# A change to a kernel

A Trainium2 kernel in raw Bass. Each change is traced through the code before it is run; then its result is given, and at the end why.

## The inputs

From the reference program:

~~~python
kernel_name = 'mk_vit_tower_d1_tok_img512_r4_1c4fde'
~~~

The reference program's inputs, by name, type and shape:

~~~text
x: float32 [8, 512, 64, 2]
L0_tok_w1: float32 [64, 8]
L0_tok_w2: float32 [64, 8]
L0_tok_w3: float32 [64, 64]
L0_tok_w4: float32 [64, 8]
L0_tok_w5: float32 [64, 8]
L0_tok_w6: float32 [64, 64]
L0_tok_w7: float32 [64, 8]
L0_tok_w8: float32 [64, 8]
L0_tok_w9: float32 [64, 64]
L0_tok_w10: float32 [64, 8]
L0_tok_w11: float32 [64, 8]
L0_tok_w12: float32 [64, 64]
L0_tok_alpha: float32 [1]
L0_tok_gamma: float32 [1]
L0_attn_norm_g: float32 [128]
L0_attn_norm_b: float32 [128]
L0_attn_W_in: float32 [256, 128]
L0_attn_W_res: float32 [256, 256]
L0_attn_A: float32 [256]
L0_attn_W_B: float32 [256, 128]
L0_attn_w_delta: float32 [128]
L0_attn_b_delta: float32 []
L0_attn_ro_g: float32 [256]
L0_attn_ro_b: float32 [256]
L0_attn_W_ro: float32 [128, 256]
L0_attn_b_ro: float32 [128]
L0_attn_W_gate: float32 [128, 128]
L0_attn_b_gate: float32 [128]
L0_ffn_Wa: float32 [3, 160, 160]
L0_ffn_ba: float32 [3, 160]
L0_ffn_Ws: float32 [3, 160, 160]
L0_ffn_bs: float32 [3, 160]
~~~

## The kernel

This version passes the check below. Parts that the changes do not touch are left out, as marked.

~~~python
from contextlib import ExitStack
import numpy as np
import concourse.bass as bass
from concourse import mybir
F32 = mybir.dt.float32
F16 = mybir.dt.float16
BF16 = mybir.dt.bfloat16
I32 = mybir.dt.int32
ALU = mybir.AluOpType
ACT = mybir.ActivationFunctionType
AX_X = mybir.AxisListType.X
B, L, C = 8, 512, 64
D = C // 8
P = 128
NA = 4
NQ = L // P
NT = NQ * B
H = 256
NH = H // P
# ... lines 20 to 22 left out
AHEAD = 9
ROW = P // NA
STACK = 3
PV = C + 2
# ... lines 27 to 31 left out
MATS = COLS_AT + 3 * NH + 3
# ... lines 33 to 41 left out
def build(nc, x, w_wall, w_mats, w_rows, out):
    ctx = ExitStack()
    with ctx:
        def sb(name, shape, dt=F32):
            return ctx.enter_context(nc.sbuf_tensor(name, shape, dt))
        def sem(name):
            return ctx.enter_context(nc.semaphore(name))
# ... lines 49 to 53 left out
        mats = sb("mats", [P, MATS])
        res_raw = mats[:, 0:NH * H]
        in_raw = mats[:, 512:768]
        b_raw = mats[:, 768:1024]
        ro_raw = mats[:, 1024:1280].rearrange("p (m k) -> p m k", m=NH)
        gate_t = mats[:, GATE_AT:GATE_AT + P + 1]
        a_cols, ro_g_cols, ro_b_cols = (mats[:, COLS_AT + n * NH:COLS_AT + n * NH + NH] for n in range(3))
        cols = mats[:, COLS_AT + 3 * NH:COLS_AT + 3 * NH + 3]
# ... lines 62 to 73 left out
        b_t = sb("b_t", [P, H])
# ... lines 75 to 83 left out
        SSM_LEN = NH * (NQ + 1) * B * P
        keep = sb("keep", [P, SSM_LEN + 2 * P])
        values = keep[:, 0:B * NQ * NA * VW // 2].bitcast(F16).rearrange("p (n a w) -> p n a w", a=NA, w=VW)
        q_stack = keep[:, B * NQ * NA * VW // 2:B * NQ * NA * VW // 2 + B * L // 2].bitcast(F16).rearrange("p (b l) -> p b l", b=B)
# ... lines 88 to 118 left out
        x_hat = sb("x_hat", [P, P])
        x_hat_t = sb("x_hat_t", [P, P])
        gate_pre = sb("gate_pre", [P, P])
        h_all = sb("h_all", [P, NT, P])
        gate_all = sb("gate_all", [P, NT, P])
# ... lines 124 to 131 stand in the diff
        kp_hi = kp[:, :].bitcast(BF16).rearrange("p (m b two) -> p m b two", m=NH, two=2)[:, :, :, 1]
        kp_lo = sb("kp_lo", [P, NH * B], F16)
        carry_id = sb("carry_id", [P, P], F16)
        carry_id_top = sb("carry_id_top", [P, P], BF16)
        keep_row = sb("keep_row", [P, P])
        delta = sb("delta", [P, NT])
        sp_tmp = sb("sp_tmp", [P, 3, NT])
# ... lines 139 to 146 left out
        ssm = keep[:, 0:SSM_LEN].rearrange("p (m q n) -> p m q n", m=NH, q=NQ + 1)
# ... lines 148 to 152 left out
        PS = ctx.enter_context(nc.psum_tensor("PS", [P, 8, 512], F32))
        PRE = [PS[:, i, :].rearrange("p (r m t b) -> p r m t b", r=REGIONS, m=NH, b=B) for i in range(2)]
        X = [PS[:, 2 + a, :] for a in range(NA)]
        TURNED16 = X[0].bitcast(F16)[:, 0:P]
        OUT = PS[:, 6, 0:NA * PV].rearrange("p (a w) -> p a w", a=NA)
# ... lines 158 to 163 stand in the diff
        x_loaded = [sem(f"x_loaded_{b}") for b in range(B)]
        const_ready = sem("const_ready")
        ballast_ready = sem("ballast_ready")
        bounds_turned = sem("bounds_turned")
        bounds_spread = sem("bounds_spread")
# ... lines 169 to 178 left out
        b_t_ready = sem("b_t_ready")
# ... lines 180 to 215 left out
        xn_ready = sem("xn_ready")
        gated = sem("gated")
        gate_raw = sem("gate_raw")
# ... lines 219 to 226 left out
        sigma_ready = sem("sigma_ready")
        sigma_half = sem("sigma_half")
        sp_step = sem("sp_step")
        sp_ready = sem("sp_ready")
        k_cols_free = sem("k_cols_free")
# ... lines 232 to 238 stand in the diff
        r_mean_ready = sem("r_mean_ready")
        r_squared = sem("r_squared")
        r_var_ready = sem("r_var_ready")
        r_dev_ready = sem("r_dev_ready")
        readout_scaled = sem("readout_scaled")
# ... lines 244 to 262 left out
        FREE, TWO_FREE, FOUR_FREE, EIGHT_FREE, ROWS_FREE = 1, 2, 4, 8, NH * B
# ... lines 264 to 267 left out
        def tiles_at(work, p, newest):
            for lag in range(3):
                j = newest - lag
                if 0 <= j < NT:
                    work(p + STEPS * lag, j)
        def of_a(p, first, step):
            a = (p - first) // step
            return a if 0 <= a < NA and p == first + a * step else None
# ... lines 276 to 279 left out
        def over_border(j):
            return j >= AHEAD and (j - AHEAD) % REGIONS == REGIONS - 1
        def half_q(c):
            return c // 2
        FIRST_DECAY = NT - AHEAD + 1
        FIRST_READ = FIRST_DECAY + 1
        LAGS = 5
        IN_SCAN = (BODIES - FIRST_READ) * 4
        FULL = NT - B
        SPLIT = NT - B + B // 2
# ... lines 290 to 295 stand in the diff
        def gate_of(j):
            return gate_all[:, j, :] if j < FULL else gate_last[:, j - FULL, :]
        sums_last = [one[:, FULL:NT, :] for one in (h_all, gate_all)]
        def last_quarter(j):
            pair, late = (j - FULL) % (B // 2), (j - FULL) // (B // 2)
            return pair * 2 * P + late * P
        def fed_for(j):
            return (j // 4 if j < FULL else 2 * (NQ - 1) + (j - FULL) // 2 if j < SPLIT else 2 * NQ - 1) * 8 + 8
        def body_readouts(readout, t, i):
            n = (i - FIRST_READ) * 4 + t // 4
            active = range(LAGS) if not isinstance(i, int) else range(min(LAGS, n + 1))
            readout(t % 4, n, (t // 4) % 2, active)
        def rest_of_readouts(readout):
            for n in range(IN_SCAN, NT + LAGS - 1):
                for u in range(4):
                    readout(u, n, n % 2, range(max(0, n - NT + 1), LAGS), alone=True)
# ... lines 312 to 317 left out
        block = ctx.enter_context(nc.Block())
        @block.sync
        def _(sp):
            sp.dma_start(wall[:, :], w_wall).then_inc(wall_loaded, 16)
            for b in range(B):
# ... lines 323 to 328 stand in the diff
                    sp.dma_start(h_last[rows_to, half * B // 2:half * B // 2 + B // 2, :],
                                 h_all[rows_from, FULL + side:NT:2, :]).then_inc(halves_moved, 16)
            sp.wait_ge(gate_scaled, NT)
            for half in range(2):
                for side in range(2):
                    rows_to, rows_from = (slice(n * HALF, n * HALF + HALF) for n in (side, half))
                    sp.dma_start(gate_last[rows_to, half * B // 2:half * B // 2 + B // 2, :],
                                 gate_all[rows_from, FULL + side:NT:2, :]).then_inc(halves_moved, 16)
            for j in range(0, FULL):
                sp.wait_ge(r_out, j + 1)
                sp.dma_start(out_v[:, tile_q(j):tile_q(j) + 1, j % B:j % B + 1, :], gate_all[:, j:j + 1, :]).then_inc(out_done, 16)
            for j in range(FULL, NT):
                sp.wait_ge(r_out, j + 1)
                pair = (j - FULL) % (B // 2)
                first = L - P + (j - FULL) // (B // 2) * HALF
                for side in range(2):
                    sp.dma_start(out[2 * pair + side, first:first + HALF, :], gate_last[side * HALF:side * HALF + HALF, j - FULL, :]
                                 ).then_inc(out_done, 16)
            sp.wait_ge(out_done, 16 * (NT + B))
        @block.gpsimd
        def _(pool):
            g = nc.gpsimd
            for one in start_free:
                pool.sem_inc(one, FREE)
            for two in start_two_free:
                pool.sem_inc(two, TWO_FREE)
            for eight in (read_piece, ssm_done):
                pool.sem_inc(eight, EIGHT_FREE)
# ... lines 357 to 371 left out
            g.memset(xn[:, :, 0:1], 0.0)
# ... lines 373 to 377 left out
            def root(first, last, n):
                pool.wait_ge(sc_step, n)
                g.tensor_tensor(s_two[:, first:last], s_col[:, first:last], minus_half[:, :].to_broadcast([P, last - first]), ALU.pow
# ... lines 381 to 390 left out
            def gate_scale(j):
                pool.wait_ge(norm_ready, j + 1)
                if j > 1:
                    pool.wait_ge(gate_raw, j - 1)
# ... lines 395 to 397 left out
            def work(p, j):
                i = j + p // STEPS - AHEAD
# ... lines 400 to 405 left out
            def mixes():
                pool.wait_ge(mix_made, 1)
                pool.wait_ge(scaled, 2)
                for b in range(B):
                    last = g.tensor_scalar(mix_s[:, b, :], mix[:, :], inv_s[:, b:b + 1], None, ALU.mult)
                last.then_inc(mix_ready, 1)
# ... lines 412 to 419 left out
            for j in range(AHEAD - 1):
# ... lines 421 to 424 left out
            for i in range(FIRST_DECAY):
                for p in range(STEPS):
                    tiles_at(work, p, i + AHEAD)
            def readout(u, n, e, active, alone=False):
                def blend_ends(j):
# ... lines 430 to 437 left out
                    g.tensor_tensor(now, r_base, r_diff, ALU.add).then_inc(h2_ready, 1)
                if 3 in active and u == 0 and n <= IN_SCAN:
                    blend_ends(n - 3)
                if 1 in active and u == 2:
                    j = n - 1
                    pool.wait_ge(r_squared, 2 * j + 2)
                    g.tensor_tensor(r_var[:, :], r_ss[:, 1 - e, :], r_eps[:, :], ALU.add).then_inc(r_var_ready, 1)
# ... lines 445 to 448 left out
                if 3 in active and u == 2:
# ... lines 450 to 454 left out
                    g.tensor_tensor(ln_small[:, s, 0:1], ln_mv[:, s, 1:2], eps_col[:, :], ALU.add).then_inc(ln_var_ready, 1)
# ... lines 456 to 462 left out
                if 2 in active and u == 3 and not alone:
# ... lines 464 to 470 left out
                    g.tensor_tensor(r_base, r_act[:, e, 1, :], now, ALU.add).then_inc(r_base_ready, 1)
            pool.wait_ge(h_ready, NT)
            pool.wait_ge(gate_scaled, NT)
# ... lines 474 to 481 left out
        def _(act):
            a_ = nc.scalar
            act.dma_start(mats[:, :], w_mats).then_inc(mats_loaded, 16)
            act.dma_start(rows[:, :], w_rows.to_broadcast([P, ROWS])).then_inc(rows_loaded, 16)
            act.preload_act_table(ACT.Exp)
            def square(b):
                act.wait_ge(x_loaded[b], 16)
                a_.activation(h_all[:, b * NQ:b * NQ + NQ, :].rearrange("p n c -> p (n c)"), x_t[:, b, :], ACT.Square, accum_out=energy[:, b:b + 1]).then_inc(squared, 1)
            def evacuate(b, k):
# ... lines 491 to 493 left out
                if k < 2:
                    if b > 0:
                        act.wait_ge(stacked, n - 3)
                    a_.activation(rounded[:, k, :], PS[:, n % 2, :], ACT.Identity, scale=sign_s[:, k, b:b + 1],
                                  bias=k_bias[:, b:b + 1] if k else 0.0).then_inc(rounded_ready, 1)
                else:
                    if n == 2:
                        act.wait_ge(const_ready, 3)
                    v1 = values[:, b * NQ + 2 * (k - 2):b * NQ + 2 * (k - 2) + 2, :, 0:C].rearrange("p n a c -> p (n a) c")
                    a_.activation(v1, PS[:, n % 2, :].rearrange("p (a c) -> p a c", c=C), ACT.Identity, scale=s_col[:, b:b + 1]
# ... lines 504 to 508 left out
            def weights_of(j, a):
# ... lines 510 to 513 left out
                a_.activation(prob[:, a, :], X[a], ACT.Exp, scale=e_of[j % B])
            def high_part(j, a):
                if j > 0:
                    act.wait_ge(pv_done, (j - 1) * NA + a + 1)
                a_.activation(prob_hi[:, a, :], X[a], ACT.Exp, scale=e_of[j % B]).then_inc(prob_ready, 1)
            def heads(j):
                act.wait_ge(coef_ready, j + 1)
                for k in range(2):
                    last = a_.activation(o_mul[:, k, :], OUT[:, 2 * k, 0:C], ACT.Copy, scale=coef[:, 2 * k:2 * k + 1])
                last.then_inc(o_ready, 1)
            def hat_taken(j):
# ... lines 525 to 528 left out
                a_.activation(x_hat_t[:, :], MISC[:, 0:P], ACT.Copy).then_inc(hat_copied, 1)
                a_.activation(xn[:, b, 1 + q * P:1 + q * P + P], MISC[:, 0:P], ACT.Identity, scale=cols[:, 0:1], bias=cols[:, 1:2]
                              ).then_inc(xn_ready, 1)
            def gate_tanh(j):
                act.wait_ge(gate_raw, j + 1)
                a_.activation(gate_all[:, j, :], gate_pre[:, :], ACT.Tanh, scale=0.5).then_inc(gate_ready, 1)
            def gate_half(j):
                act.wait_ge(gate_ready, j + 1)
                a_.activation(gate_all[:, j, :], gate_all[:, j, :], ACT.Identity, scale=0.5, bias=half_col[:, :]).then_inc(gate_scaled, 1)
            def work(p, j):
                a = of_a(p, 8, 2)
                if a is not None:
                    weights_of(j, a)
                a = of_a(p, 9, 2)
                if a is not None:
# ... lines 544 to 546 left out
                if p == (30 if j == NT - 1 else hat_slot(33, j)) and j >= AHEAD - 1:
                    gate_tanh(j)
                if p == (31 if j == NT - 1 else hat_slot(36, j)) and j >= AHEAD - 1:
                    gate_half(j)
            def scan(t, i, r):
                act.wait_ge(pre_ready, i * STEPS + (t + 1))
                pre = PRE[t % 2][:, r, :, t // 2, :]
                a_.activation(y16[:, :].rearrange("p (m b) -> p m b", m=NH), pre, ACT.Tanh, scale=back).then_inc(y16_ready, 1)
                a_.activation(ys[:, :, bass.ds(i * STEPS + (1 + t), 1)].rearrange("p (m b) o -> p m (b o)", m=NH), pre,
                              ACT.Tanh, scale=back).then_inc(acted, 1)
                a_.activation(kp[:, :].rearrange("p (m b) -> p m b", m=NH), pre, ACT.Copy, scale=keep_scale
# ... lines 558 to 567 left out
            for j in range(AHEAD - 1):
# ... lines 569 to 594 left out
            for p in range(8, STEPS):
                work(p, AHEAD - 1)
                if p == 13:
                    gate_tanh(AHEAD - 2)
            act.wait_ge(wt_ready, 2)
            back = act.alloc_register("back")
# ... lines 601 to 611 stand in the diff
                    tiles_at(work, t, i + AHEAD)
            def decay(n):
                c, m = n // 2, n % 2
                act.wait_ge(spread, 4 * c + 4)
                a_.activation(ssm[:, m, 1 + c // 2, (c % 2) * 4 * P:(c % 2) * 4 * P + 4 * P], PS[:, 2 + c % 4, :], ACT.Exp,
                              scale=a_cols[:, m:m + 1]).then_inc(decayed, 1)
            def readout(u, n, e, active, alone=False):
                def norm(j, s):
# ... lines 620 to 622 left out
                    a_.activation(gate_of(j),
                                  h_of(j), ACT.Identity,
                                  scale=ln_small[:, s, 0:1], bias=ln_small[:, s, 2:3]).then_inc(r_out, 1)
                def gelu(j):
                    act.wait_ge(readout_scaled, j + 1 + TWO_FREE)
                    act.wait_ge(h2_ready, j - 1 + TWO_FREE)
                    a_.activation(r_act[:, e, :, :], r_pre[:, e, :, :], ACT.Gelu).then_inc(r_gelu, 1)
                def mean_of(j, r, e):
                    act.wait_ge(read_piece, j * 4 + 2 * r + 2 + EIGHT_FREE)
                    a_.activation(r_mean[:, e, r:r + 1], PS[:, read_banks(j, e) + r, 3 * P:3 * P + 1], ACT.Copy).then_inc(r_mean_ready, 1)
                def spread_of(j, r, e):
# ... lines 634 to 636 left out
                    pairs = PS[:, read_banks(j, e) + r, 0:NH * P].rearrange("p (m n) -> p m n", m=NH)
                    a_.activation(r_sq, pairs, ACT.Square, bias=r_mean[:, e, r:r + 1], accum_out=r_ss[:, e, r:r + 1]
# ... lines 639 to 647 left out
                    mean_of(n, 0, e)
                if 4 in active and u == 3:
                    norm(n - 4, e)
            act.wait_ge(sp_step, 4)
            a_.activation(sp_tmp[:, 0, FULL:NT], sp_tmp[:, 0, FULL:NT], ACT.Exp, scale=-1.0).then_inc(sp_ready, 1)
# ... lines 653 to 658 stand in the diff
            for i in range(FIRST_READ, BODIES):
                for t in range(STEPS):
                    scan(t, i, i % REGIONS)
                    if i == FIRST_READ and t < 2:
                        decay(STEPS - 2 + t)
                    if i == FIRST_READ and t == 2:
# ... lines 665 to 668 left out
        def _(dve):
# ... lines 670 to 675 left out
            def patterns():
# ... lines 677 to 679 left out
                for k, (row, size) in enumerate(((STACK + 2 * D, D), (STACK + D, D), (0, STACK - 1), (STACK - 1, 1))):
                    v.reduce_sum(picked[:, k, :], at[:, :, row:row + size], AX_X)
                seq(v.tensor_scalar(picks[:, 0, 0, 0:1], ident[:, 0:1], 1.0, None, ALU.mult))
                seq(v.reduce_sum(pat[:, :], picked[:, :, :], AX_X))
                v.tensor_scalar(sign[:, :], pat[:, 0:2], 2.0, -1.0, ALU.mult, ALU.add)
# ... lines 685 to 694 left out
            def squared_scales(first, last, group):
                dve.wait_ge(energy_summed, group + 1)
                v.tensor_scalar(s_col[:, first:last], MISC[:, first:last], col_max[:, :], 4.0, ALU.mult, ALU.max).then_inc(sc_step, 1)
            def scales(first, last, group):
                size = last - first
                at = slice(first, last)
# ... lines 701 to 710 left out
                v.scalar_tensor_tensor(k_bias[:, at], up[:, at], -1.0, shift_pat[:, :].to_broadcast([P, size]), ALU.mult, ALU.add)
                v.scalar_tensor_tensor(e_col[:, at], inv_s[:, at], float(D) ** -0.5, inv_s[:, at], ALU.mult, ALU.mult
                                       ).then_inc(scaled, 1)
            def stack(b, k):
                n_ = b * 4 + k
                dve.wait_ge(rounded_ready, n_ + 1)
                if k < 2:
                    out_, exact = (q_stack, k_stack)[k][:, b, :], pick_s[:, k, b:b + 1]
                    v.scalar_tensor_tensor(out_, PS[:, n_ % 2, :], exact, rounded[:, k, :], ALU.mult, ALU.subtract).then_inc(stacked, 1)
                else:
                    vals = values[:, b * NQ + 2 * (k - 2):b * NQ + 2 * (k - 2) + 2, :, :].rearrange("p n a w -> p (n a) w")
                    v.scalar_tensor_tensor(vals[:, :, PV:VW], PS[:, n_ % 2, :].rearrange("p (a c) -> p a c", c=C), s_col[:, b:b + 1],
# ... lines 723 to 726 left out
            def row_bounds():
# ... lines 728 to 731 left out
                v.scalar_tensor_tensor(setup[:, 18:19], setup[:, 20:21], NORM_MAX, setup[:, 21:22], ALU.mult, ALU.add
# ... lines 733 to 738 left out
            def input_rows(t, i):
                if (t, i) == (9, 0):
                    v.tensor_scalar(inv_a[:, :], a_row, 1e-8, None, ALU.add).then_inc(inv_a_step, 1)
# ... lines 742 to 746 left out
                if (t, i) == (6, 3):
                    dve.wait_ge(inv_a_step, 5)
                    v.scalar_tensor_tensor(b_t[:, :], b_raw, -1.0, inv_a[:, :], ALU.mult, ALU.mult).then_inc(b_t_ready, 1)
            def readout_gains():
                for m in range(NH):
                    last = v.tensor_scalar(ro_s[:, m, :], ro_raw[:, m, :], ro_g_cols[:, m:m + 1], float(H) ** 0.5, ALU.mult, ALU.mult)
                last.then_inc(ro_scaled, 1)
# ... lines 754 to 794 left out
            def readout_weights():
# ... lines 796 to 800 left out
                v.tensor_tensor(ro_row[:, :], PS[:, 0, P:2 * P], b_ro_row, ALU.add).then_inc(wt_ready, 1)
# ... lines 802 to 824 left out
            def queries(j):
                b, q = j % B, j // B
                dve.wait_ge(shift_turned, j + 1)
                v.tensor_tensor(q_tile[:, :], TURNED16, q_stack[:, b, q * P:q * P + P], ALU.add).then_inc(q_ready, 1)
# ... lines 829 to 832 left out
            def head_sums(j):
                dve.wait_ge(o_ready, j + 1)
                for k in range(2):
                    last = v.scalar_tensor_tensor(h_all[:, j, k * C:k * C + C], OUT[:, 2 * k + 1, 0:C], coef[:, 2 * k + 1:2 * k + 2],
                                                  o_mul[:, k, :], ALU.mult, ALU.add)
                last.then_inc(h_ready, 1)
            def moments(j):
# ... lines 840 to 848 left out
                v.tensor_scalar(small[:, sl, 1:2], mean_var[:, sl, 1:2], EPS, None, ALU.add).then_inc(stat_ready, 1)
# ... lines 850 to 856 left out
            def hat_copy(j):
# ... lines 858 to 860 left out
                v.tensor_copy(x_hat_t[:, :], MISC[:, 0:P]).then_inc(hat_copied, 1)
            def normed(j):
                b, q = j % B, j // B
                v.tensor_scalar(xn[:, b, 1 + q * P:1 + q * P + P], MISC[:, 0:P], cols[:, 0:1], cols[:, 1:2], ALU.mult, ALU.add).then_inc(xn_ready, 1)
            def difference(j):
                b, q = j % B, j // B
                now, last = (xn[:, b, 1 + q * P - back:1 + q * P - back + P] for back in range(2))
                dst = xd[:, :].rearrange("p (q t b) -> p q t b", q=2, b=B)
                dve.wait_ge(xn_ready, j + 1)
                v.scalar_tensor_tensor(dst[:, q % 2, :, b], last, -KEEP, now, ALU.mult, ALU.add).then_inc(xd_ready, 1)
            def gate_in(j):
# ... lines 872 to 876 left out
                v.scalar_tensor_tensor(gate_pre[:, :], MISC[:, 0:P], small[:, j % 2, 4:5], b_gate_row, ALU.mult, ALU.add
                                       ).then_inc(gate_raw, 1)
# ... lines 879 to 918 left out
            def softplus_step(k, cols, step, exp_ready):
# ... lines 920 to 924 left out
                if k == 0:
                    one = v.tensor_scalar(z, z, setup[:, 12:13], None, ALU.add)
                elif k == 1:
                    one = v.tensor_scalar(square, z, -1.0, None, ALU.mult)
                elif k == 2:
                    one = v.tensor_scalar(delta[:, cols], z, 0.0, None, ALU.max)
                elif k == 3:
                    one = v.tensor_tensor(small_exp, z, square, ALU.max)
                elif k == 4:
                    one = v.tensor_scalar(square, small_exp, 2.0, None, ALU.add)
                elif k == 5:
                    one = v.reciprocal(square, square)
                elif k == 6:
                    one = v.tensor_tensor(ratio, small_exp, square, ALU.mult)
                elif k == 7:
                    one = v.tensor_tensor(square, ratio, ratio, ALU.mult)
                elif k == 8:
                    one = v.tensor_scalar(series, square, 1.0 / 15, None, ALU.mult)
                elif k < 15:
                    one = v.scalar_tensor_tensor(series, series, 1.0 / (2 * (15 - k) + 1), square, ALU.add, ALU.mult)
                elif k == 15:
                    one = v.scalar_tensor_tensor(series, series, 1.0, ratio, ALU.add, ALU.mult)
                else:
                    one = v.scalar_tensor_tensor(delta[:, cols], series, 2.0, delta[:, cols], ALU.mult, ALU.add)
                one.then_inc(step, 1)
            def softplus_first(t, i):
# ... lines 951 to 953 left out
                if (t, i) == (5, 16):
                    dve.wait_ge(gate_raw, FULL)
# ... lines 956 to 959 left out
            def softplus(t, i):
# ... lines 961 to 963 left out
                if (t, i) == (14, FIRST_DECAY - 1):
                    dve.wait_ge(gate_raw, NT)
# ... lines 966 to 972 left out
            def sigma_row(m, j, at, size, done):
                col = tile_q(j) * P + at
                row = ys[:, bass.ds(m * B + j % B, 1), bass.ds(col + 1, size)].rearrange("p o n -> p (o n)")
                v.tensor_tensor_scan(row, keep_row[:, 0:size], row, ys[:, bass.ds(m * B + j % B, 1), bass.ds(col, 1)]
                                     .rearrange("p o n -> p (o n)"), ALU.mult, ALU.add).then_inc(done, 1)
# ... lines 978 to 1005 left out
            def last_sums(n, at, size, done):
# ... lines 1007 to 1009 left out
                first = raw[:, 0:1] if at == 0 else dst[:, (at - 1) // HALF, (at - 1) % HALF:(at - 1) % HALF + 1]
                v.tensor_tensor_scan(dst[:, at // HALF, at % HALF:at % HALF + size], keep_row[:, 0:size], raw[:, 1 + at:1 + at + size], first,
                                     ALU.mult, ALU.add).then_inc(done, 1)
            def half(n):
                dve.wait_ge(sigma_ready, (FULL - B + n // NH) * NH + NH + ROWS_FREE)
                last_sums(n, 0, HALF, sigma_half)
            def third(n):
                dve.wait_ge(sigma_half, n + 1)
                last_sums(n, HALF, THIRD, sigma_third)
# ... lines 1019 to 1040 left out
            for j in range(AHEAD - 1):
# ... lines 1042 to 1083 left out
            hat(AHEAD - 2)
            hat_copy(AHEAD - 2)
            normed(AHEAD - 2)
            difference(AHEAD - 2)
            readout_weights()
            gate_in(AHEAD - 2)
            for a in range(NA - 1):
                low_part(AHEAD - 1, a)
            for i in range(FIRST_DECAY):
                for t in range(STEPS):
# ... lines 1094 to 1096 left out
                    tiles_at(work, t, i + AHEAD)
# ... lines 1098 to 1102 left out
            def scale_reads(j, r, e):
                dve.wait_ge(r_dev_ready, j + 1 + FREE)
                dve.wait_ge(r_gelu, j - 1 + TWO_FREE)
                return v.scalar_tensor_tensor(r_pre[:, e, r, :], PS[:, read_banks(j, e) + r, 2 * P:3 * P],
                                              r_dev[:, e, r:r + 1], ro_row[:, :], ALU.mult, ALU.add)
            def ssm_row(s, c):
                if half_q(c) == NQ - 1:
                    row = c % 2 * 4 + s % 4
# ... lines 1111 to 1116 stand in the diff
                elif not (isinstance(c, int) and c == 0):
# ... lines 1118 to 1125 stand in the diff
            def recur(s, c):
                m, k = s // 4, s % 4
                n = c * 8 + s
# ... lines 1129 to 1143 stand in the diff
                dve.wait_ge(h2_ready, j + TWO_FREE)
                v.tensor_tensor(r_diff, r_act[:, e, 0, :], r_act[:, e, 1, :], ALU.subtract).then_inc(r_diff_ready, 1)
                v.tensor_tensor(r_base, r_act[:, e, 1, :], now, ALU.add).then_inc(r_base_ready, 1)
                dve.wait_ge(r_diff_ready, j + 1)
                dve.wait_ge(gate_scaled, NT)
# ... lines 1149 to 1152 left out
                v.tensor_tensor(now, r_base, r_diff, ALU.add).then_inc(h2_ready, 1)
            def readout(u, n, e, active, alone=False):
                if 0 in active and alone and u < 2:
                    for row in range(2):
                        n_row = (n - SPLIT) * 4 + u * 2 + row
                        dve.wait_ge(sigma_third, n_row + 1)
                        last_sums(n_row, HALF + THIRD, THIRD, sigma_last)
# ... lines 1160 to 1176 left out
            dve.wait_ge(pv_done, NA * NT)
            v.memset(ssm[:, :, 0, :].rearrange("p m (b n) -> p m b n", b=B)[:, :, :, P - 1:P], 0.0).then_inc(ssm_zeroed, 1)
            dve.wait_ge(ssm_zeroed, 1)
            for t in range(STEPS):
                scan(t, FIRST_DECAY, FIRST_DECAY % REGIONS)
                sigma(t, FIRST_DECAY)
                softplus(t, FIRST_DECAY)
                if t >= 4:
                    dve.wait_ge(decayed, 2 if t < 8 else 4)
                    feed((t - 4) % 8, (t - 4) // 8)
            for i in range(FIRST_READ, BODIES):
                for t in range(STEPS):
                    scan(t, i, i % REGIONS)
                    sigma(t, i)
                    if i == FIRST_READ and t == 3:
                        dve.wait_ge(decayed, 2 * 2 * NQ)
                    n = (i - FIRST_READ) * 4 + t // 4
                    if t % 4 == 0 and n > 1:
                        scale_reads(n - 2, 1, n % 2).then_inc(readout_scaled, 1)
                    f = FED_EARLY + (i - FIRST_READ) * 8 + t // 2
                    if t % 2 == 0 and f <= 8 * 2 * NQ:
                        recur((f - 1) % 8, (f - 1) // 8)
                    elif t % 2 == 1 and f < 8 * 2 * NQ:
# ... lines 1200 to 1203 left out
        def _(pe):
            t_ = nc.tensor
            def project(b, k):
                n = b * 4 + k
                bank = PS[:, n % 2, :]
# ... lines 1209 to 1212 left out
                if k < 2:
                    t_.matmul(bank, wall[:, k * P:k * P + P], x_t[:, b, :], start=True, stop=True).then_inc(projected, 1)
                else:
                    for one in range(2):
                        at = (2 * (k - 2) + one) * P
                        last = t_.matmul(bank[:, one * H:one * H + H], x_t[:, b, at:at + P], wall[:, 2 * P:], start=one == 0, stop=True,
                                         skip_group_check=True)
                    last.then_inc(projected, 1)
            def sum_energy(first, last, group):
                pe.wait_ge(squared, last)
                t_.matmul(MISC[:, first:last], ones[:, :], energy[:, first:last], start=True, stop=True).then_inc(energy_summed, 1)
            def sum_readout():
                pe.wait_ge(ro_scaled, 1)
                pe.wait_ge(stacked, 4 * B)
                for m in range(NH):
                    t_.matmul(PS[:, 0, 0:P], ones[:, :], ro_s[:, m, :], start=m == 0, stop=m == 1, skip_group_check=True)
                for m in range(NH):
                    last = t_.matmul(PS[:, 0, P:2 * P], ro_b_cols[:, m:m + 1].to_broadcast([P, P]), ro_raw[:, m, :], start=False, stop=m == 1,
                                     skip_group_check=True)
                last.then_inc(ro_summed, 1)
            def keep_clock(bank, size=512):
                t_.matmul(bank[:, 0:size], ident16[:, :], ballast[:, 0:size], start=True, stop=True, skip_group_check=True)
            def clock_bank(n, times):
                pe.wait_ge(stacked, 4 * B - 1 + n)
                for one in range(times):
                    keep_clock(PS[:, n, :])
            def rows(a):
                return slice(a * ROW, a * ROW + ROW)
            def score(j, a):
# ... lines 1242 to 1246 left out
                t_.matmul(X[a], q_stack[rows(a), b, q * P:q * P + P], k_stack[rows(a), b, :], start=True, stop=True
                          ).then_inc(scored, 1)
            def turn_shift(j):
                pe.wait_ge(shift_ready, j + 1)
                t_.transpose(TURNED16, shift_rows[:, :], ident16[:, :]).then_inc(shift_turned, 1)
            def turn_scores(j):
                b = j % B
                pe.wait_ge(q_ready, j + 1)
                for k in range(NQ):
                    for a in range(NA):
                        last = t_.matmul(X[a][:, k * P:k * P + P], k_stack[rows(a), b, k * P:k * P + P], q_tile[rows(a), :],
                                         start=k == 0, stop=k == NQ - 1, skip_group_check=True)
                last.then_inc(turned_ready, 1)
            def weigh_high(j, a):
# ... lines 1261 to 1266 left out
                for k in range(NQ):
                    lhs, vals = prob_hi[:, a, k * P:k * P + P], values[:, b * NQ + k, a, :]
                    t_.matmul(OUT[:, a, :], lhs, vals[:, 0:PV], start=a == 0 and k == 0, stop=False, skip_group_check=True)
                    t_.matmul(OUT[:, a, 0:C], lhs, vals[:, PV:VW], start=False, stop=False, skip_group_check=True)
            def weigh_low(j, a):
                b = j % B
                pe.wait_ge(prob_lo_ready, j * NA + a + 1)
                for k in range(NQ):
                    last = t_.matmul(OUT[:, a, :], prob_lo[:, a, k * P:k * P + P], values[:, b * NQ + k, a, 0:PV], start=False,
                                     stop=a == NA - 1 and k == NQ - 1, skip_group_check=True)
                last.then_inc(pv_done, 1)
            def turn_hat(j):
                pe.wait_ge(hat_ready, j + 1)
                if j > 0:
                    pe.wait_ge(gate_raw, j)
                t_.transpose(MISC[:, 0:P], x_hat[:, :], ident[:, :]).then_inc(hat_turned, 1)
            def gate(j):
                pe.wait_ge(hat_copied, j + 1)
                pe.wait_ge(xn_ready, j + 1)
                t_.matmul(MISC[:, 0:P + 1], x_hat_t[:, :], gate_t, start=True, stop=True).then_inc(gated, 1)
            def work(p, j):
# ... lines 1288 to 1294 left out
                for a in range(NA):
                    if p == ((12, 14, 18, 18) if over_border(j) else (12, 14, 15, 18) if j < AHEAD else (11, 13, 16, 18))[a]:
# ... lines 1297 to 1304 left out
            def scan(t, i, r):
                n = i * STEPS + (t + 1)
                dst = PRE[t % 2][:, r, :, t // 2, :]
                def spread_out(wts, st):
                    for k in range(NH):
                        for m in range(NH):
                            t_.matmul(dst[:, m, :], wts[:, k, m * P:m * P + P], st[:, k * B:k * B + B], start=False, stop=False,
                                      skip_group_check=True)
                pe.wait_ge(y16_ready, n)
                spread_out(res_hi, y16)
                spread_out(res_lo, y16)
# ... lines 1316 to 1322 stand in the diff
                spread_out(res_hi, y_lo)
                pe.wait_ge(kp_lo_ready, n)
                t_.matmul(dst, carry_id[:, :], kp_lo[:, :].rearrange("p (m b) -> p m b", m=NH), start=False, stop=True,
                          skip_group_check=True).then_inc(pre_ready, 1)
            def fill(m, par, i, r, regions=2):
                src = xd[:, :].rearrange("p (i t two b) -> p i two t b", i=2 * B, two=2, b=B)
                first = i % (2 * B)
                t_.matmul(PRE[par][:, r:r + regions, m, :, :], in_t[:, m * P:m * P + P], src[:, first:first + regions, par, :, :],
                          start=r == 0 and m == 0, stop=True, skip_group_check=True)
# ... lines 1332 to 1343 left out
            def turn_bounds():
                pe.wait_ge(bounds_ready, 1)
                t_.matmul(X[1][0:3, 0:P], setup[:, 16:19], ident[:, :], start=True, stop=True).then_inc(bounds_turned, 1)
            def spread_bounds():
                pe.wait_ge(amax_ready, 1)
                pe.wait_ge(cvec_ready, 1)
                t_.matmul(SPREAD[:, 0:3], ones[0:3, :], bound_diag[0:3, :], start=True, stop=True, skip_group_check=True)
                t_.matmul(SPREAD[:, 3:4], ones[:, :], setup[:, 11:12], start=False, stop=True, skip_group_check=True
# ... lines 1352 to 1359 stand in the diff
                    if early and (t == 3 or not behind):
                        pad(SPARE, 240)
                        pad(SPARE, 220)
                elif t == 1:
                    if early and not behind:
# ... lines 1365 to 1369 left out
                        pad(X[1], 240 if t == 4 and behind else 440)
                        if t == 6 or not fill_at:
                            pad(X[1], 500)
                elif t == 7:
                    if tile:
                        pad(X[1], 150)
                elif t in (8, 9, 10):
                    if early:
                        pe.wait_ge(gate_raw, j - 1)
                        for n in range(2 if fill_at else 4):
                            pad(MISC, 245)
                elif tile and t > 10 and (t < 15 or not border):
                    pe.wait_ge(prob_ready, j * NA + 1)
                    pad(X[0], 440)
                    if t == (11 if border else 12):
                        pad(X[0], 240)
                    if t == 14 and not border:
                        pad(X[0], 440)
                if early and not tile and (4 <= t <= 7 or t >= 11):
                    pe.wait_ge(prob_ready, NT * NA)
# ... lines 1390 to 1396 left out
            t_.matmul(X[0], ones[:, :], wall_sq, start=True, stop=True).then_inc(walls_summed, 1)
# ... lines 1398 to 1414 left out
            for j in range(AHEAD - 1):
                turn_scores(j)
                if j == 0:
                    for n in range(4):
                        keep_clock(MISC, 256)
                    project(1, 0)
                    project(1, 1)
                    for n in range(8):
                        keep_clock(MISC, 256)
                if j + 1 < B:
                    project(j + 1, 2)
                if j == AHEAD - 2:
                    sum_readout()
                if j > 0:
                    pe.wait_ge(gate_raw, j - 1)
                    for n in range(4):
                        keep_clock(MISC, 256)
# ... lines 1432 to 1458 left out
                if j > 0:
                    pe.wait_ge(gate_raw, j)
                    for n in range(2):
                        keep_clock(MISC, 256)
            turn_scores(AHEAD - 1)
            for n in range(4):
                keep_clock(PS[:, 1, :])
            turn_hat(AHEAD - 2)
            for n in range(3):
                keep_clock(PS[:, 1, :])
            weigh_high(AHEAD - 1, 0)
            gate(AHEAD - 2)
            for n in range(4):
                keep_clock(PS[:, 1, :])
            weigh_high(AHEAD - 1, 1)
            for n in range(4):
                keep_clock(PS[:, 1, :])
            weigh_high(AHEAD - 1, 2)
# ... lines 1477 to 1479 left out
            fill(1, 0, 0, 0, 1)
            for i in range(FIRST_DECAY):
                for t in range(STEPS):
                    if t == 15 and i % REGIONS == REGIONS - 1:
                        pe.wait_ge(xd_ready, min(i + AHEAD, NT))
# ... lines 1485 to 1496 stand in the diff
                    pe.wait_ge(decayed, 2 * (c - 4) + 2)
                dst = PS[:, 2 + c % 4, (n % 4) * P:(n % 4) * P + P]
                if n >= FULL:
                    dst = PS[:, 2 + c % 4, :].rearrange("p (k h s n) -> p k h s n", h=2, s=2, n=HALF)[:, n % 4 // 2, :, n % 2, :]
                t_.matmul(dst, delta[:, n:n + 1].to_broadcast([P, P]), ident[:, :],
                          start=True, stop=True).then_inc(spread, 1)
            def read_one(r, m, j, e):
                bank = PS[:, read_banks(j, e) + r, :]
                if j < FULL:
                    src = ys[:, m * B + j % B, 1 + (j // B) * P:1 + (j // B) * P + P] if r == 0 else ssm[:, m, j // B + 1, (j % B) * P:(j % B) * P + P]
                else:
                    at = last_quarter(j)
                    src = sums_last[m][:, j - FULL, :] if r == 0 else ssm[:, m, NQ, at:at + P]
                if m == 0:
                    t_.transpose(bank[:, 0:P], src, ident[:, :])
                one = t_.matmul(bank[:, NH * P:NH * P + P + 1], src, ro_pair[:, m, :], start=m == 0, stop=m == NH - 1, skip_group_check=True)
                if m == 1:
                    one = t_.transpose(bank[:, P:2 * P], src, ident[:, :])
                one.then_inc(read_piece, 1)
            def readout(u, n, e, active, alone=False):
                if 1 in active and u == 0:
                    read_one(1, 1, n - 1, 1 - e)
                if 0 in active and u == 1:
# ... lines 1520 to 1525 left out
                    if alone and n == IN_SCAN:
                        pe.wait_ge(ssm_done, NT * NH + EIGHT_FREE)
# ... lines 1528 to 1531 left out
                    if alone or n < 4 or n >= FULL:
                        keep_clock(PS[:, read_banks(n, e), :])
                    read_one(0, 0, n, e)
                if 0 in active and u == 2:
                    read_one(0, 1, n, e)
                if 0 in active and u == 3:
                    pe.wait_ge(ssm_done, fed_for(n) + EIGHT_FREE)
                    if alone or n < 4 or n >= FULL:
# ... lines 1540 to 1546 stand in the diff
                scan_body(t, FIRST_DECAY, FIRST_DECAY % REGIONS)
                if t == 12:
# ... lines 1549 to 1556 stand in the diff
                    if i == FIRST_READ and t == 0:
                        pe.wait_ge(decayed, 12)
                    if i == FIRST_READ and t == 2:
                        for n in range(2):
# ... lines 1561 to 1569 stand in the diff
    get = lambda name: np.asarray(inputs[name])
    wall = np.zeros((P, 2 * P + NA * C), np.float32)
    for a, (q, k, v) in enumerate(((0, 0, 0), (0, 1, 1), (1, 1, 1), (1, 0, 0))):
        w_q, w_k, w_v = (get(f"L0_tok_w{3 * a + n + 1}") for n in range(3))
        for g in range(3):
            at = a * ROW + STACK + g * D
# ... lines 1576 to 1582 left out
    mats = np.concatenate([by_rows(attn("W_res").T), attn("W_in").T, attn("W_B").T, by_rows(attn("W_ro").T), attn("W_gate").T,
                           np.zeros((P, 1), np.float32), halves("A"), halves("ro_g"), halves("ro_b"),
# ... lines 1585 to 1587 left out
    assert mats.shape == (P, MATS)
    return {"in_wall": wall, "in_mats": np.ascontiguousarray(mats), "in_rows": rows}
# ... lines 1590 to 1600 left out
~~~

## The check

Each version is built for the chip and then run in the instruction-level simulator with its race detector on. The run must end, and the outputs must be finite and agree with the reference within bounds. A version can fail by a data race, a semaphore race, a deadlock, NaN or inf, wrong values, a read of memory that it has not written, or a refusal by the build. The simulator fills memory that was never written with NaN and refuses most reads of bytes that still belong to an earlier tile.

## Change 1, to the kernel above

~~~diff
--- before.py
+++ after.py
@@ -124,8 +124,10 @@
         xn = sb("xn", [P, B, 1 + L])
         xd = sb("xd", [P, 2 * P * B])
         z_all = sb("z_all", [P, NT])
-        h_last = sb("h_last", [P, B, P])
-        gate_last = sb("gate_last", [P, B, P])
+        last = sb("last", [P, NH, B, P])
+        h_last, gate_last = last[:, 0, :, :], last[:, 1, :, :]
+        drives = sb("drives", [P, NH, 2 * B + B // 2, P])
+        late_drives = mats[:, 0:B * P].rearrange("p (m k n) -> p m k n", m=NH, n=P)
         y16 = sb("y16", [P, NH * B], F16)
         y_lo = sb("y_lo", [P, NH * B], F16)
         kp = sb("kp", [P, NH * B])
@@ -158,6 +160,7 @@
         SPARE = PS[:, 6, NA * PV:512]
         MISC = PS[:, 7, :]
         SPREAD = MISC[:, 288:292]
+        DRIVE = MISC[:, 512 - NH * P:512]
         wall_loaded = sem("wall_loaded")
         mats_loaded = sem("mats_loaded")
         rows_loaded = sem("rows_loaded")
@@ -232,7 +235,8 @@
         spread = sem("spread")
         decayed = sem("decayed")
         ssm_zeroed = sem("ssm_zeroed")
-        ssm_fed = sem("ssm_fed")
+        drive_made = sem("drive_made")
+        drive_taken = sem("drive_taken")
         ssm_scaled = sem("ssm_scaled")
         ssm_done = sem("ssm_done")
         read_piece = sem("read_piece")
@@ -290,6 +294,22 @@
         HALF = P // 2
         THIRD = HALF // 2
         FED_EARLY = STEPS - 4
+        FIRST_DRIVE = 4
+        LATE_DRIVE = FIRST_DRIVE + AHEAD - 2
+        def drives_of(j):
+            q, b = j // B, j % B
+            if q == 0:
+                return last[:, :, b, :]
+            if j < NT - B // 2:
+                return drives[:, :, j - B, :]
+            return late_drives[:, :, b - B // 2, :]
+        def drive_count(j):
+            return j + 1
+        def early_drive(i):
+            return i - FIRST_DRIVE if FIRST_DRIVE <= i < FIRST_DRIVE + LATE_DRIVE else None
+        def late_drive(i):
+            j = i + AHEAD - 2
+            return j if LATE_DRIVE <= j < NT - 1 else None
         assert IN_SCAN == SPLIT
         def h_of(j):
             return h_all[:, j, :] if j < FULL else h_last[:, j - FULL, :]
@@ -323,6 +343,7 @@
                 sp.dma_start(x_t[:, b, :], x[:, b, :]).then_inc(x_loaded[b], 16)
             out_v = out.rearrange("b (q p) c -> p q b c", p=P)
             sp.wait_ge(h_ready, NT)
+            sp.wait_ge(ssm_done, B * NH + EIGHT_FREE)
             for half in range(2):
                 for side in range(2):
                     rows_to, rows_from = (slice(n * HALF, n * HALF + HALF) for n in (side, half))
@@ -601,11 +622,18 @@
             act.reg_load(back, setup[0:1, 7:8].bitcast(I32))
             keep_scale = act.alloc_register("keep_scale")
             act.reg_load(keep_scale, setup[0:1, 24:25].bitcast(I32))
+            def take_drive(j):
+                act.wait_ge(drive_made, drive_count(j))
+                a_.activation(drives_of(j), DRIVE.rearrange("p (m n) -> p m n", m=NH), ACT.Copy).then_inc(drive_taken, 1)
             for i in range(FIRST_DECAY):
                 for t in range(STEPS):
                     scan(t, i, i % REGIONS)
                     if t == 5 and i < AHEAD - 1:
                         gate_half(i)
+                    if t == 2 and early_drive(i - 1) is not None:
+                        take_drive(early_drive(i - 1))
+                    if t == 7 and late_drive(i) is not None:
+                        take_drive(late_drive(i))
                     if (t, i) == (7, 17):
                         act.wait_ge(sp_first, 4)
                         a_.activation(sp_tmp[:, 0, 0:FULL], sp_tmp[:, 0, 0:FULL], ACT.Exp, scale=-1.0).then_inc(sp_first_ready, 1)
@@ -653,6 +681,8 @@
             act.wait_ge(pv_done, NA * NT)
             for t in range(STEPS):
                 scan(t, FIRST_DECAY, FIRST_DECAY % REGIONS)
+                if t == 0:
+                    take_drive(NT - 1)
                 if t >= 2:
                     decay(t - 2)
             act.wait_ge(k_cols_free, 1)
@@ -1111,6 +1141,8 @@
                     pairs = ssm[:, s // 4, NQ, :].rearrange("p (k h s n) -> p k h s n", h=2, s=2, n=HALF)
                     return pairs[:, row // 2, :, row % 2, :]
                 return ssm[:, s // 4, half_q(c) + 1, (c % 2) * 4 * P + (s % 4) * P:(c % 2) * 4 * P + (s % 4) * P + P]
+            def drive_row(s, c):
+                return drives_of(half_q(c) * B + c % 2 * 4 + s % 4)[:, s // 4, :]
             def feed(s, c):
                 if s > 0:
                     recur(s - 1, c)
@@ -1118,8 +1150,8 @@
                     recur(7, c - 1)
                 feed_scaled(s, c)
             def feed_scaled(s, c):
-                dve.wait_ge(ssm_fed, c * 8 + s + 1)
-                fed = PS[:, 6 + s % 2, 0:P]
+                dve.wait_ge(drive_taken, drive_count(half_q(c) * B + c % 2 * 4 + s % 4))
+                fed = drive_row(s, c)
                 if half_q(c) == NQ - 1:
                     fed = fed.rearrange("p (h n) -> p h n", h=2)
                 v.scalar_tensor_tensor(fed, ssm_row(s, c), 1.0, fed, ALU.subtract, ALU.mult).then_inc(ssm_scaled, 1)
@@ -1129,15 +1161,16 @@
                 row = ssm_row(s, c)
                 dve.wait_ge(ssm_scaled, n + 1)
                 dve.wait_ge(ssm_done, n - 7 + EIGHT_FREE)
+                fed = drive_row(s, c)
                 first = ssm[:, m, half_q(c), (c % 2) * 4 * P + k * P + P - 1:(c % 2) * 4 * P + k * P + P]
                 if half_q(c) == NQ - 1:
-                    v.tensor_tensor_scan(row[:, 0, :], row[:, 0, :], PS[:, 6 + s % 2, 0:HALF], first, ALU.mult, ALU.add
+                    v.tensor_tensor_scan(row[:, 0, :], row[:, 0, :], fed[:, 0:HALF], first, ALU.mult, ALU.add
                                          ).then_inc(ssm_halved, 1)
                     dve.wait_ge(ssm_halved, n - 8 * 2 * (NQ - 1) + 1)
-                    v.tensor_tensor_scan(row[:, 1, :], row[:, 1, :], PS[:, 6 + s % 2, HALF:P], row[:, 0, HALF - 1:HALF], ALU.mult, ALU.add
+                    v.tensor_tensor_scan(row[:, 1, :], row[:, 1, :], fed[:, HALF:P], row[:, 0, HALF - 1:HALF], ALU.mult, ALU.add
                                          ).then_inc(ssm_done, 1)
                 else:
-                    v.tensor_tensor_scan(row, row, PS[:, 6 + s % 2, 0:P], first, ALU.mult, ALU.add).then_inc(ssm_done, 1)
+                    v.tensor_tensor_scan(row, row, fed, first, ALU.mult, ALU.add).then_inc(ssm_done, 1)
             def blend(j, e):
                 now = h_of(j)
                 dve.wait_ge(r_gelu, j + 1 + TWO_FREE)
@@ -1316,7 +1349,7 @@
                 pe.wait_ge(kp_ready, n)
                 t_.matmul(dst, carry_id_top[:, :], kp_hi, start=False, stop=False,
                           skip_group_check=True)
-                zeros = 112 if i < FIRST_DECAY else 0
+                zeros = 112 if i != FIRST_DECAY else 0
                 if zeros:
                     t_.matmul(PS[:, t % 2, 0:zeros], ident16[:, :], ballast[:, 0:zeros], start=False, stop=False, skip_group_check=True)
                 pe.wait_ge(lo_ready, n)
@@ -1352,8 +1385,27 @@
                           ).then_inc(bounds_spread, 1)
             def pad(at, size):
                 t_.matmul(at[:, 0:size], ident16[:, :], ballast[:, 0:size], start=False, stop=True, skip_group_check=True)
+            def drive(j):
+                b, q = j % B, j // B
+                pe.wait_ge(b_t_ready, 1)
+                if j > 0:
+                    pe.wait_ge(drive_taken, drive_count(j - 1))
+                pe.wait_ge(xn_ready, j + 1)
+                for m in range(NH):
+                    one = t_.matmul(DRIVE[:, m * P:m * P + P], b_t[:, m * P:m * P + P], xn[:, b, 1 + q * P:1 + q * P + P],
+                                    start=True, stop=True, skip_group_check=True)
+                one.then_inc(drive_made, 1)
             def pads(t, i):
                 j = i + AHEAD
+                if t == 6 and late_drive(i) is not None:
+                    drive(late_drive(i))
+                    return
+                if t == 10 and early_drive(i) is not None:
+                    drive(early_drive(i))
+                    return
+                if t == 14 and j == NT:
+                    drive(NT - 1)
+                    return
                 tile, early, fill_at = j < NT, j <= NT, i % REGIONS < 2 and t in (4, 5, 8, 9)
                 border, behind = i % REGIONS == REGIONS - 1, i % REGIONS == 0
                 if t in (2, 3):
@@ -1485,12 +1537,6 @@
                     scan_body(t, i, i % REGIONS)
                     pads(t, i)
                     tiles_at(work, t, i + AHEAD)
-            def feed(s, c):
-                m, k = s // 4, s % 4
-                pe.wait_ge(ssm_done, c * 8 + (s - 1) + EIGHT_FREE)
-                t_.matmul(PS[:, 6 + s % 2, 0:P], b_t[:, m * P:m * P + P],
-                          xn[:, (c % 2) * 4 + k, 1 + half_q(c) * P:1 + half_q(c) * P + P],
-                          start=True, stop=True).then_inc(ssm_fed, 1)
             def spread_delta(n):
                 c = n // 4
                 if c >= 4:
@@ -1540,7 +1586,6 @@
                         keep_clock(PS[:, read_banks(n, e) + 1, :])
                     read_one(1, 0, n, e)
             pe.wait_ge(pv_done, NA * NT)
-            pe.wait_ge(b_t_ready, 1)
             pe.sem_inc(k_cols_free, 1)
             pe.wait_ge(sp_first, 17)
             for t in range(STEPS):
@@ -1549,8 +1594,6 @@
                     pe.wait_ge(sp_step, 17)
                 spread_delta(2 * t)
                 spread_delta(2 * t + 1)
-                if t >= 4:
-                    feed((t - 4) % 8, (t - 4) // 8)
             for i in range(FIRST_READ, BODIES):
                 for t in range(STEPS):
                     scan_body(t, i, i % REGIONS)
@@ -1561,9 +1604,6 @@
                             keep_clock(PS[:, 3, :])
                     if i == FIRST_READ and t == 4:
                         pe.wait_ge(decayed, 2 * 2 * NQ)
-                    f = FED_EARLY + (i - FIRST_READ) * 8 + t // 2
-                    if t % 2 == 0 and f < 8 * 2 * NQ:
-                        feed(f % 8, f // 8)
                     body_readouts(readout, t, i)
             rest_of_readouts(readout)
 def pack(inputs):
~~~

### Trace

**Step 1. Inventory, in diff order.**
- Buffers: `h_last` and `gate_last` become halves of `last`. `drives` is added, [P, 2, 20, P] F32. `late_drives` aliases `mats[:, 0:1024]`.
- PSUM: `DRIVE` is bank 7, columns 256 to 511.
- Semaphores: `ssm_fed` goes; `drive_made` and `drive_taken` come.
- Helpers: `FIRST_DRIVE`, `LATE_DRIVE`, `drives_of`, `drive_count`, `early_drive`, `late_drive`.
- Sync: one more wait, on `ssm_done`, before the `h_last` copies.
- Scalar: `take_drive` at t == 2, at t == 7, and once in body FIRST_DECAY.
- Vector: `feed_scaled` and `recur` read and write SBUF drives in place of banks 6 and 7.
- Tensor: `zeros` is 112 in every body but FIRST_DECAY. `drive` is added, called from `pads` at t == 6, 10, 14. `feed` and its calls go, and so does the late `b_t_ready` wait.

**Step 2. Storage and its lifetimes.**
`last` holds 2·8·128 floats, the same as the two old tensors. `drives` adds 2·20·128·4 = 20480 bytes per partition. Many allocations are left out, so no total can be formed. Tiles 0..7 map to `last`, 8..27 to `drives` slots 0..19, and 28..31 to `late_drives` slots 0..3; all are in range.
Can the sync copy overwrite a live drive in `last`? It now waits for `ssm_done` at 16 + 8, meaning all 16 rows of c = 0 and 1 have been scanned. Those rows are the only users of tiles 0..7, so the wait closes it.
Can `late_drives` overwrite live `b_raw`? `b_raw` is read at (6, 3), and tile 28 would come at body 21. The printed readers are long finished.

**Step 3. Operands.**
The new matmul takes F32 `b_t` and `xn` and writes 128 columns at 256 or 384 of bank 7, inside one bank. Scalar reads 256 PSUM columns and writes F32 to SBUF. Vector then uses SBUF operands only. All are legal engine and memory pairs. The Trainium skill (PSUM page) says a starting matmul clears the written-bits of its bank but not the data. Each half of `DRIVE` is a single group that nothing accumulates onto later, so the second half's `start=True` leaves the first half's data intact.

**Step 4. The `zeros` change.**
Bodies 25..31 now add `ballast` into columns 0:112 of `PS[:, t % 2]`. Bodies 0..23 do the same in the passing version, between the same waits on `kp_ready` and `lo_ready`. Columns 0:112 belong to region 0. If a fill's start has cleared bits at 64:112, a zero is written there and the m = 1 fill adds to it. That needs `ballast` to be zero and still held; its definition is left out. This point lies late in the run in any case.

**Step 5. Which tile is driven in which body?**
`AHEAD = 9` and `FIRST_DRIVE = 4`, so `LATE_DRIVE = 4 + 9 - 2 = 11`.
`early_drive(i)` is `i - 4` for 4 <= i < 15: tiles 0..10 in bodies 4..14, at t == 10.
`late_drive(i)` is `i + 7` where 11 <= i + 7 < 31: tiles 11..30 in bodies 4..23, at t == 6.
`pads(t, i)` is called for every t and every i in `range(FIRST_DECAY)`, and FIRST_DECAY = 32 - 9 + 1 = 24.
The resulting Tensor issue order is: body 4, t 6: tile 11; body 4, t 10: tile 0; body 5, t 6: tile 12; body 5, t 10: tile 1; and so on to body 14. Then come tiles 22..30 alone, and tile 31 at t == 14 of body 23, where j == NT. The tiles interleave, and the first one issued is 11, not 0.

**Step 6. Do the counts follow that order?**
`drive_count(j)` returns `j + 1`, the count for tiles issued as 0, 1, 2, and so on. In `drive(11)`:
- `pe.wait_ge(b_t_ready, 1)` needs Vector's instruction at (6, 3), in body 3, and is met.
- `if j > 0: pe.wait_ge(drive_taken, drive_count(j - 1))` asks for `drive_taken` >= 11.

Who has incremented `drive_taken` by then? Only `take_drive` does, after `act.wait_ge(drive_made, drive_count(j))`. No `drive` was issued in bodies 0..3, so `drive_made` is 0.
Could an initial credit help? The semaphore is new. `feed_scaled` waits for it with no free offset, and no added line increments it at the start. The lists behind `start_free` are left out but unchanged, so they cannot name it. The value is 0 against 11.

**Step 7. Can Scalar or another engine break the wait?**
Scalar's first `take_drive` is at t == 7 of body 4, tile 11, and waits for `drive_made` >= 12. The t == 2 call in body 4 uses `early_drive(3)`, which is None. `drive_made` is incremented only by `one.then_inc(drive_made, 1)` inside `drive`, behind the Tensor engine's blocked wait. Tensor waits are in program order, so `drive(0)` at t == 10 is never reached. Scalar meanwhile needs `pre_ready` for the next scan step, which also comes from Tensor. Vector is starved as well. No schedule changes this, because both waits depend on later instructions of the same blocked stream.

**Step 8. Remaining places.**
The removed `feed` also carried the `ssm_done` wait that protected banks 6 and 7. Those banks no longer hold fed rows, and `recur` reads the SBUF row after `ssm_scaled`. `DRIVE` shares bank 7 with the hat and gate columns. Scalar may read it near Tensor's MISC writes, and the order depends partly on left-out `work` lines. That could not appear before the first `drive` matmul, which is never issued.
Bodies 0..3 execute the same instructions as before: `early_drive`, `late_drive` and the new `pads` branches are inactive there, and `zeros` is 112 as before.

**Step 9. Weighing.**
The certain fault is the wait in `drive(11)` at body 4, t == 6: it needs 11 takes when none can have happened. It precedes any possible bank 7 conflict or effect of the late zeros. The space total is the one open build question, and nothing printed shows it exceeded. The forecast is a deadlock.

Verdict before the run: it deadlocks (chance of passing: 3 in 100).

### Result

The version deadlocked.

~~~text
DeadlockException: Deadlock detected!
simulate(): machine quiescent with 21 timeline(s) still parked — deadlock:
  core 0 I-12668: parked on SemWait { wait: SyncWait { sync_type: semaphore, id: 182, ant_name: Some("drive_taken"), wait_mode: sem_ge_imm, wait_value: Some(11), wait_reg: None }, receive_overhead_ns: 12 }
  core 0 I-1904: parked on SemWait { wait: SyncWait { sync_type: semaphore, id: 166, ant_name: Some("pre_ready"), wait_mode: sem_ge_imm, wait_value: Some(72), wait_reg: None }, receive_overhead_ns: 8 }
  core 0 I-355: parked on SemWait { wait: SyncWait { sync_type: semaphore, id: 171, ant_name: Some("lo_ready"), wait_mode: sem_ge_imm, wait_value: Some(75), wait_reg: None }, receive_overhead_ns: 8 }
  core 0 I-5804: parked on SemWait { wait: SyncWait { sync_type: semaphore, id: 144, ant_name: Some("shift_turned"), wait_mode: sem_ge_imm, wait_value: Some(14), wait_reg: None }, receive_overhead_ns: 7 }
[cut]
~~~

## Trying a fix

Steps 5 and 6 found this fault: `drive(11)`, issued first, is parked on `drive_taken` at 11, and `pre_ready` 72 is the starved next scan step. Counts must follow the issue order 11, 0, 12, 1; correcting `drive_count` serves every waiter. The message is cut.

~~~diff
--- before.py
+++ after.py
@@ -305,5 +305,7 @@
             return late_drives[:, :, b - B // 2, :]
         def drive_count(j):
-            return j + 1
+            if j < LATE_DRIVE:
+                return 2 * j + 2
+            return min(2 * (j - LATE_DRIVE) + 1, j + 1)
         def early_drive(i):
             return i - FIRST_DRIVE if FIRST_DRIVE <= i < FIRST_DRIVE + LATE_DRIVE else None
@@ -1389,6 +1391,6 @@
                 b, q = j % B, j // B
                 pe.wait_ge(b_t_ready, 1)
-                if j > 0:
-                    pe.wait_ge(drive_taken, drive_count(j - 1))
+                if drive_count(j) > 1:
+                    pe.wait_ge(drive_taken, drive_count(j) - 1)
                 pe.wait_ge(xn_ready, j + 1)
                 for m in range(NH):
~~~

Tiles 11, 0, 12, 1 now count 1, 2, 3, 4; tiles 21 and 10 count 21 and 22, and tiles 22 to 31 count 23 to 32. Scalar takes them in that order, each before the next drive needs `DRIVE`. No storage is added. The open risks are a bank 7 conflict with MISC and a reader of `mats` in left-out lines, both hidden until now; neither is visible in the printed code, so a pass is likely. Chance of passing: 82 in 100.

The patched version failed with a data race.

~~~text
PsumBankConflict: PSUM bank conflict (core 0): PE WRITE(PS) and the earlier Activation READ(PS) both use PSUM bank 7, partitions 0-31, and nothing orders them: the earlier instruction is Activation instruction #424 and engine PE is only synchronized with Activation instructions through #423. Two engines may not access one 2048-byte PSUM bank within the same 32-partition quadrant at the same time, reads included and whether or not their bytes overlap (here partitions 0-127 on Activation and 0-127 on PE): the bank is one single-ported RAM per partition and the hardware does not arbitrate. On trn2 the NEFF runs to completion and NRT reports TRAINIUM_NC_ERROR_TYPE_PSUM_COLLISION (NRT_EXEC_COMPLETED_WITH_ERR, code 1004), a colliding read can return corrupted data and a colliding Activation or DVE write is mostly dropped; measured for every pairing of a PE write, an Activation read or write and a DVE read or write in one block, clean across quadrants and across banks. Order the two with a semaphore wait, or put them on different banks. (neuron-cc's scheduler fences such pairs, in a pass co
~~~

### A second try, on top of the first

The deadlock is gone, and a bank 7 conflict that it hid now shows; the message is cut. Tensor writes there with nothing ordering it after the read by Activation #424, and is synchronized only through #423. Likely #423 is the `kp` copy of `scan(7)`, which `scan(8)` waits for through `kp_ready`, and #424 the `take_drive` behind it. `pads` at t == 8 then writes `MISC`, waiting only for `gate_raw`. Separate columns do not help. The early take, one body late, has the same gap, and `drive` never waits for Vector's read in `gate_in`. Each drive must begin after `gate_raw` and end only once taken, as DRIVE has no other bank. Takes therefore move to the drive's own step, the late drive to t == 8, where `pads` already waits for that `gate_raw`, and tile 31 behind the loop.

~~~diff
--- before.py
+++ after.py
@@ -633,7 +633,7 @@
                     if t == 5 and i < AHEAD - 1:
                         gate_half(i)
-                    if t == 2 and early_drive(i - 1) is not None:
-                        take_drive(early_drive(i - 1))
-                    if t == 7 and late_drive(i) is not None:
+                    if t == 10 and early_drive(i) is not None:
+                        take_drive(early_drive(i))
+                    if t == 8 and late_drive(i) is not None:
                         take_drive(late_drive(i))
                     if (t, i) == (7, 17):
@@ -682,8 +682,7 @@
             a_.activation(sp_tmp[:, 0, FULL:NT], sp_tmp[:, 0, FULL:NT], ACT.Exp, scale=-1.0).then_inc(sp_ready, 1)
             act.wait_ge(pv_done, NA * NT)
+            take_drive(NT - 1)
             for t in range(STEPS):
                 scan(t, FIRST_DECAY, FIRST_DECAY % REGIONS)
-                if t == 0:
-                    take_drive(NT - 1)
                 if t >= 2:
                     decay(t - 2)
@@ -1391,6 +1390,5 @@
                 b, q = j % B, j // B
                 pe.wait_ge(b_t_ready, 1)
-                if drive_count(j) > 1:
-                    pe.wait_ge(drive_taken, drive_count(j) - 1)
+                pe.wait_ge(gate_raw, j + 1)
                 pe.wait_ge(xn_ready, j + 1)
                 for m in range(NH):
@@ -1398,14 +1396,12 @@
                                     start=True, stop=True, skip_group_check=True)
                 one.then_inc(drive_made, 1)
+                pe.wait_ge(drive_taken, drive_count(j))
             def pads(t, i):
                 j = i + AHEAD
-                if t == 6 and late_drive(i) is not None:
+                if t == 8 and late_drive(i) is not None:
                     drive(late_drive(i))
                     return
                 if t == 10 and early_drive(i) is not None:
                     drive(early_drive(i))
-                    return
-                if t == 14 and j == NT:
-                    drive(NT - 1)
                     return
                 tile, early, fill_at = j < NT, j <= NT, i % REGIONS < 2 and t in (4, 5, 8, 9)
@@ -1589,4 +1585,5 @@
                     read_one(1, 0, n, e)
             pe.wait_ge(pv_done, NA * NT)
+            drive(NT - 1)
             pe.sem_inc(k_cols_free, 1)
             pe.wait_ge(sp_first, 17)
~~~

Tensor now issues nothing between a drive and its take, so no later bank 7 write can meet Scalar's read, and `gate_raw` with `xn_ready` orders the earlier reads. The issue order and counts stay. The new risk is a deadlock if Scalar's left-out work before t == 8 or t == 10 needs Tensor work of that same step; nothing printed suggests it. A late `mats` reader or the later `zeros` remain unproven, so a pass is likely but not sure. Chance of passing: 77 in 100.

The patched version passed the check.

The run confirms the count order and the bank 7 fences together, not each hunk alone; the patched version was not run on a chip. It cures both faults but over-orders: "must ... end only once taken" is false, since a `drive_taken` wait before the next bank 7 write suffices, and Tensor's overlap with the take is lost. "serves every waiter" is false: `drive(11)` would still wait for `drive_count(10)` = 22. The early take's "same gap" and #423 guess at left-out lines; the next `drive` already waited before t == 8. That each drive needs its own `gate_raw` wait is not shown: Scalar's `gate_tanh` waits for the same count, at a step set by the left-out `hat_slot`, and may already have ordered Vector's read.

## Why change 1 failed

A threshold must be reachable by increments that do not depend on the waiting stream getting past that wait. Here `drive_taken` can count only drives that Tensor issued before the wait, and `drive(11)` is the first. Before the change, `ssm_fed` was counted as `c * 8 + s + 1`, the order in which `feed` was called, so count and issue order agreed. Semaphores on a chip would block the same way, so a chip would hang too (not run).

The second fault has another rule. The Trainium skill (PSUM page) says that two engines may not use one bank and 32-partition quadrant at the same time, whichever columns they touch. So a Scalar or Vector read of bank 7 and a Tensor write there need an order between them.

Before the change, `feed` used banks 6 and 7 only after Tensor's wait for `pv_done` at `NA * NT`, behind all the bodies that call `pads`. In those bodies `pads` waited for `gate_raw` before writing `MISC`. Nothing printed ordered the late take's read of `DRIVE` before those pads at t == 8.

The trace in hindsight. The forecast of a deadlock was right, and steps 5 and 6 decided it. The build accepted the kernel, which closes step 2's open space total. Step 4's doubt about `ballast` is settled for this check alone: the patched version keeps the later `zeros` and passed. Step 8's doubt about bank 7 was real. It stayed hidden until the counts were mended, and then failed the run as a conflict between a Tensor write and a Scalar read. In the printed lines, `pad(MISC, 245)` at t == 8 could follow `drive` at t == 6 with no wait for Scalar's read, so the first try's "neither is visible in the printed code" was false for bank 7. The patched version waits for `gate_raw` before each drive and for `drive_taken` after it, and moves the last drive behind the loop. Who waits for `lo_ready` >= 75 is not printed.

To carry over. When a change numbers a handshake by tile index, write out the issue order of all callers for the first trips and compare each wait's threshold with the increments that can happen while the stream is parked at it, above all where two interleaved streams share one counter. Then check that each access to a shared PSUM bank is ordered against every other engine's access to the same bank and 32-partition quadrant, whatever the columns.
